# A change to a kernel

A Trainium2 kernel in raw Bass. Each change is traced through the code before it is run; then its result is given, and at the end why.

## The inputs

From the reference program:

~~~python
kernel_name = 'mk_lm_tower_d1_tok_ids768_r4_8b66a6'
~~~

The reference program's inputs, by name, type and shape:

~~~text
x: int32 [4, 512]
L0_tok_emb: float32 [8000, 192]
L0_tok_norm_w: float32 [2, 192]
L0_tok_in_proj_w: float32 [2, 192, 768]
L0_tok_conv_w: float32 [2, 384, 1, 4]
L0_tok_conv_b: float32 [2, 384]
L0_tok_x_proj_w: float32 [2, 384, 44]
L0_tok_dt_proj_w: float32 [2, 12, 384]
L0_tok_dt_proj_b: float32 [2, 384]
L0_tok_A_log: float32 [2, 384, 16]
L0_tok_D: float32 [2, 384]
L0_tok_out_proj_w: float32 [2, 384, 192]
L0_attn_ln_w: float32 [192]
L0_attn_ln_b: float32 [192]
L0_attn_W_in: float32 [13104, 192]
L0_attn_W_dt: float32 [384, 48]
L0_attn_conv_w: float32 [384, 4]
L0_attn_conv_b: float32 [384]
L0_attn_A_log: float32 [384, 16]
L0_attn_Dskip: float32 [384]
L0_attn_dt_bias: float32 [384]
L0_attn_norm_w: float32 [384]
L0_attn_W_res: float32 [384, 192]
L0_attn_W_out: float32 [192, 384]
L0_ffn_w_in: float32 [1024, 192]
L0_ffn_g_in: float32 [192]
L0_ffn_w_out: float32 [192, 512]
L0_ffn_g_out: float32 [512]
~~~

## The kernel

This version passes the check below. Parts that the changes do not touch are left out, as marked.

~~~python
import numpy as np
def build_program(nc, t, out):
    from contextlib import ExitStack
    import concourse.bass as bass
    from concourse import mybir
    f32, bf16, f16 = mybir.dt.float32, mybir.dt.bfloat16, mybir.dt.float16
    i32 = mybir.dt.int32
    ALU, ACT, AX = mybir.AluOpType, mybir.ActivationFunctionType, mybir.AxisListType
    ds = bass.ds
    P = 128
    SEQS, T = t["x"].shape
    VOCAB, DM = t["L0_tok_emb"].shape
    LAYERS, DI, NS = t["L0_tok_A_log"].shape
    K = t["L0_attn_conv_w"].shape[1]
    R = t["L0_tok_dt_proj_w"].shape[1]
    RM = t["L0_attn_W_dt"].shape[1]
    HID = t["L0_ffn_w_out"].shape[1]
    NC = DI // P
    TT = T // P
    HK = DM // 2
# ... lines 21 to 23 left out
    TILES = MIX_TILES + GROUPS * NS
# ... lines 25 to 27 left out
    with ctx:
        ctx.enter_context(nc.allow_non_contiguous_dma(reason="small parameters, one element per partition"))
        used = [0]
        def sb(name, shape, dt):
            n = int(np.prod(shape[1:])) * (4 if dt in (f32, i32) else 2)
            used[0] += (n + 31) // 32 * 32
            return ctx.enter_context(nc.sbuf_tensor(name, list(shape), dt))
        def sem(name):
            return ctx.enter_context(nc.semaphore(name))
        ps = ctx.enter_context(nc.psum_tensor("ps", [P, 8, 512], f32))
        C_BANK, XR_BANK, Z_BANK, DTP_BANK = (4, 7), (5, 6, 5), (6, 6, 6), (5, 6, 5)
        def bank(i, p0=0, p1=P, n=512):
            return ps[p0:p1, i, 0:n]
        h = sb("h", [P, SEQS * TT, DM], f32)
        ident = sb("ident", [P, P], f32)
        ident_b = sb("ident_b", [P, P], bf16)
        ones = sb("ones", [P, P], f32)
# ... lines 45 to 106 left out
        delta2 = sb("delta2", [P, 2, NC, T], f32)
        xdt2 = sb("xdt2", [P, 2, NC, T], f32)
        zs2 = sb("zs2", [P, 2, NC, T], f32)
        decay = sb("decay", [P, 2, NC, T], f32)
        dbu = sb("dbu", [P, 2, NC, T], f32)
        hs = sb("hs", [P, NC, T], f32)
        b_sb = sb("b_sb", [P, 2, T], f32)
        xr_pad = sb("xr_pad", [P, NC, K - 1 + T], f32)
        xc = sb("xc", [P, NC, T], f32)
        sp_e = sb("sp_e", [P, NC, T], f32)
        tokbuf = sb("tokbuf", [P, TT, 2 * P], f32)
        stat = sb("stat", [P, 64], f32)
        A_tok = sb("A_tok", [P, LAYERS, NC, NS], f32)
        cw_tok = sb("cw_tok", [P, LAYERS, NC, K], f32)
        cb_tok = sb("cb_tok", [P, LAYERS, NC], f32)
        D_tok = sb("D_tok", [P, LAYERS, NC], f32)
        dtb_tok = sb("dtb_tok", [P, LAYERS, NC], f32)
        nw_tok = sb("nw_tok", [HK, LAYERS, 2], f32)
        A_mix = sb("A_mix", [P, NC, NS], f32)
        cw_mix = sb("cw_mix", [P, NC, K], f32)
        cb_mix = sb("cb_mix", [P, NC], f32)
        D_mix = sb("D_mix", [P, NC], f32)
        dtb_mix = sb("dtb_mix", [P, NC], f32)
        nw_mix = sb("nw_mix", [P, NC], f32)
        lnp = sb("lnp", [P, 2, 2], f32)
        lnr = sb("lnr", [P, 2, DM], f32)
        sm = sb("sm", [P, 8], f32)
        rmax = sb("rmax", [P, TILES], f32)
        rinv = sb("rinv", [P, 2, NS], f32)
        rraw = sb("rraw", [P, NS], f32)
        scratch = sb("scratch", [P, 64], f32)
# ... lines 138 to 144 stand in the diff
        stages = [buf[:, :, :, :].rearrange("p a c t -> p (a c t)")[:, 0:NS * DM].rearrange("p (n k) -> p n k", n=NS) for buf in (decay, xdt2)]
        scaled_a = dbu[:, :, :, :].rearrange("p a c t -> p (a c t)")[:, 0:NS * P].rearrange("p (n k) -> p n k", n=NS)
        scaled_b = d2.rearrange("p a x -> p (a x)")[:, 0:NS * P].rearrange("p (n k) -> p n k", n=NS)
        delta_m, xdt_m, zs_m, y_m = delta2[:, 0], xdt2[:, 0], zs2[:, 0], zs2[:, 1]
        b_m = delta2[:, 1]
        splits = xdt2[:, 1].rearrange("p c t -> p (c t)").bitcast(f16).rearrange("p (a t) -> p a t", t=T)
        xh0, xl0, xh1, xl1 = splits[:, 0, :], splits[:, 1, :], splits[:, 2, :], splits[0:DM - P, 3, :]
        hlnT = sp_e
# ... lines 153 to 159 stand in the diff
            first = 4 * (k - 2) if isinstance(q, int) and q == 0 else q * NS - (NS - 2 * 4) + 4 * k
            return slice(first, first + n) if isinstance(first, int) else ds(first, n)
        def w_before(q, k):
            return 8 * q - 4 + 2 * k
        def w_groups(eng, body):
            body(0, 0)
            body(1, 1)
            with eng.Fori(0, GROUPS // 2 - 1) as i:
# ... lines 168 to 171 left out
        S = {}
        def s(name):
            if name not in S:
                S[name] = sem(name)
            return S[name]
# ... lines 177 to 181 left out
        def _(sp):
            def load(dst, src, name="par_loaded"):
                if name == "par_loaded":
                    loads[0] += 1
                sp.dma_start(dst, src).then_inc(s(name), 16)
            sp.wait_ge(s("xp_cleared"), 1)
            sp.dma_start(ids[:, :], t["x"].rearrange("b (j p) -> p (b j)", p=P)).then_inc(ids_loaded, 16)
            def tower_weights(it):
                lay = it // SEQS
                if not isinstance(it, int) or it > 0:
                    sp.wait_ge(s("z_done"), NC * it)
                load(in_w[:, :, :], t["L0_tok_in_proj_w"][ds(lay, 1), :, :].rearrange("l (a p) n -> p (l a) n", p=HK), "in_w_loaded")
                if not isinstance(it, int) or it > 0:
                    sp.wait_ge(s("dtp_done"), NC * it)
# ... lines 196 to 200 left out
                if not isinstance(it, int) or it > 0:
                    sp.wait_ge(s("out_done"), it)
                load(out_w[:, :, :], t["L0_tok_out_proj_w"][ds(lay, 1), :, :].rearrange("l (c p) n -> p (l c) n", p=P), "out_w_loaded")
            for l in range(LAYERS):
# ... lines 205 to 209 left out
                load(nw_tok[:, l], t["L0_tok_norm_w"][l].rearrange("(a p) -> p a", p=HK))
            tower_weights(0)
            load(A_mix[:, :, :], t["L0_attn_A_log"].rearrange("(c p) n -> p c n", p=P))
            load(cw_mix[:, :, :], t["L0_attn_conv_w"].rearrange("(c p) k -> p c k", p=P))
            for dst, name in ((cb_mix, "conv_b"), (D_mix, "Dskip"), (dtb_mix, "dt_bias"), (nw_mix, "norm_w")):
                load(dst[:, :], t["L0_attn_" + name].rearrange("(c p) -> p c", p=P))
            for k, name in enumerate(("L0_attn_ln_w", "L0_attn_ln_b")):
                col = t[name].rearrange("(k o) -> k o", o=1)
                load(lnp[:, 0, k:k + 1], col[0:P, :])
                load(lnp[0:DM - P, 1, k:k + 1], col[P:DM, :])
                load(lnp[DM - P:P, 1, k:k + 1], col[P:DM, :])
                load(lnr[:, k, :], t[name].rearrange("(o k) -> o k", o=1).to_broadcast([P, DM]))
            assert loads[0] == N_PAR
            with sp.Fori(1, ITS) as it:
                tower_weights(it)
            sp.wait_ge(s("stage_cleared"), 1)
            load(stages[0][:, 0:2 * NC, :], t["L0_attn_W_in"][0:2 * DI, :].rearrange("(a p) k -> p a k", p=P), "w_staged_even")
            load(stages[0][0:RM, 2 * NC, :], t["L0_attn_W_in"][2 * DI:2 * DI + RM, :], "w_staged_even")
            rows_bc = t["L0_attn_W_in"][2 * DI + RM:, :].rearrange("(g p n) k -> g p n k", p=P, n=NS)
            def stage_group(q, odd):
                if not isinstance(q, int) or q > 1:
                    sp.wait_ge(s("w_scaled"), w_before(q - 1, 0))
                load(stages[odd], rows_bc[ds(q - 1, 1)].rearrange("g p n k -> p (g n) k"), ("w_staged_even", "w_staged_odd")[odd])
            stage_group(1, 1)
            with sp.Fori(0, GROUPS // 2 - 1) as i:
                stage_group(2 * i + 2, 0)
                stage_group(2 * i + 3, 1)
            stage_group(GROUPS, 0)
            sp.wait_ge(s("w_scaled"), w_before(GROUPS, 0))
            load(stages[1][:, 0:NC, :], t["L0_attn_W_res"].rearrange("(c p) k -> p c k", p=P), "small_staged")
# ... lines 240 to 246 stand in the diff
            load(f_g2[:, :], t["L0_ffn_g_out"].rearrange("(o k) -> o k", o=1).to_broadcast([P, HID]), "f_loaded")
            with sp.Fori(0, SEQS) as b:
                sp.wait_ge(s("f_h_added"), b + 1)
                sp.dma_start(out[ds(b, 1)].rearrange("b (j p) k -> p (b j) k", p=P), h[:, ds(b * TT, TT), :]).then_inc(s("stored"), 16)
            sp.wait_ge(s("stored"), 16 * SEQS)
        @block.gpsimd
        def _(pool):
            g = nc.gpsimd
            def held():
                column[0] += 1
                g.tensor_tensor(scratch[:, column[0]:column[0] + 1], consts[:, 0:1], consts[:, 0:1], ALU.mult)
            g.memset(ident[:, :], 0.0)
            g.memset(sel, 0.0)
            pool.drain()
            g.affine_select(out=ident[:, :], in_=ident[:, :], compare_op=ALU.not_equal, fill=1.0,
# ... lines 262 to 266 left out
            g.memset(ones[:, :], 1.0).then_inc(s("consts_made"), 1)
            pool.wait_ge(s("ids_clamped"), 1)
            for j in range(SEQS * TT):
                g.indirect_dma_start(out=h[:, j, :], out_offset=None, in_=t["L0_tok_emb"][:, :],
                                     in_offset=bass.IndirectOffsetOnAxis(ap=ids[:, j:j + 1], axis=0)).then_inc(gathered, 16)
            def softplus_sum(nx):
                pool.wait_ge(s("sp_logs"), nx + 1)
                g.tensor_tensor(sp_r, sp_l, sp_r, ALU.add).then_inc(s("sp_summed"), 1)
            def xdt_product(nx, par):
                pool.drain()
                pool.wait_ge(s("delta_ready"), nx + 1)
                held()
                g.tensor_tensor(xdt2[:, 0].rearrange("p c t -> p (c t)"), d_flat(par), u_flat(par), ALU.mult).then_inc(s("xdt_ready"), 1)
# ... lines 280 to 284 left out
            def unit(it, n):
# ... lines 286 to 288 left out
                g.tensor_tensor(dbu[:, n % 2], xdt2[:, 0], b_sb[:, n % 2:n % 2 + 1, :].to_broadcast([P, NC, T]), ALU.mult)\
# ... lines 290 to 294 left out
            with pool.Fori(0, ITS - 1) as it:
# ... lines 296 to 305 left out
            def scale_group(q, odd):
                pool.wait_ge(s("w_rowmax"), q + 1)
                for k in w_steps(q):
# ... lines 309 to 312 left out
                    inv = rinv[:, odd, rows].rearrange("p (n o) -> p n o", o=1)
                    g.tensor_tensor(scaled_a[:, put, :], stages[odd][:, rows, 0:P], inv.to_broadcast([P, 4, P]), ALU.mult)
                    for k0 in (0, DM - P):
                        last = g.tensor_tensor(scaled_b[:, put, k0:k0 + DM - P], stages[odd][:, rows, P:DM], inv.to_broadcast([P, 4, DM - P]), ALU.mult)
# ... lines 317 to 324 stand in the diff
                        pool.wait_ge(s("m_b_copied"), NC * (NS * b + n) + c + 1)
                        if n >= 2 and c == 0:
                            pool.wait_ge(s("m_scan_done"), NS * b + n - 1)
                        g.tensor_tensor(dbu[:, n % 2, c, :], xdt_m[:, c, :], b_m[:, c, :], ALU.mult).then_inc(s("m_dbu_done"), 1)
            def tile_of(buf, b, j):
                return buf[:, ds(b * TT + j, 1), :].rearrange("p a k -> p (a k)")
            with pool.Fori(0, SEQS) as b:
                for j in range(TT):
                    pool.wait_ge(s("f_y_ready"), TT * b + j + 1)
                    held()
                    g.tensor_tensor(tile_of(f_yg, b, j), f_y[:, j, :], f_g2, ALU.mult).then_inc(s("f_yg_ready"), 1)
        @block.scalar
        def _(act):
            A = nc.scalar.activation
            def held():
                column[0] += 1
                A(scratch[:, column[0]:column[0] + 1], consts[:, 0:1], ACT.Copy)
            act.wait_ge(s("A_clamped"), 1)
            A(A_tok[:, :, :, :], A_tok[:, :, :, :], ACT.Exp)
            A(A_mix[:, :, :], A_mix[:, :, :], ACT.Exp).then_inc(s("A_exp"), 1)
            act.wait_ge(gathered, 16 * SEQS * TT)
            xn = tokbuf
            def p0(nx, b):
                for j in range(TT):
                    A(xn[:, j, 0:DM], h[:, ds(b * TT + j, 1), :].rearrange("p a k -> p (a k)"), ACT.Square, accum_out=stat[:, j:j + 1])
                act.drain()
                A(stat[:, 4:8], stat[:, 0:4], ACT.Sqrt, bias=eps5, scale=1.0 / DM).then_inc(s("rms_rooted"), 1)
            def p1(nx, b):
                act.wait_ge(s("rms_inv"), nx + 1)
                held()
                for j in range(TT):
                    last = A(xn[:, j, 0:DM], h[:, ds(b * TT + j, 1), :].rearrange("p a k -> p (a k)"), ACT.Copy, scale=stat[:, 8 + j:9 + j])
# ... lines 357 to 363 left out
            def p3(nx, c):
                act.wait_ge(s("xr_done"), NC * nx + c + 1)
                A(xr_pad[:, c, K - 1:], bank(XR_BANK[c]), ACT.Copy).then_inc(s("xr_copied"), 1)
            def p4(nx, par, c):
                act.wait_ge(s("z_done"), NC * nx + c + 1)
                held()
                A(zs2[:, ds(par, 1), c, :].rearrange("p a t -> p (a t)"), bank(Z_BANK[c]), ACT.Copy).then_inc(s("z_copied"), 1)
            def silu_u(nx, par):
                act.wait_ge(s("conv_done"), nx + 1)
                held()
                A(u2[:, ds(par, 1), :].rearrange("p a t -> p (a t)"), xc[:, :, :].rearrange("p c t -> p (c t)"), ACT.Silu).then_inc(s("u_ready"), 1)
            def silu_z(par):
                z = zs2[:, ds(par, 1), :, :].rearrange("p a c t -> p (a c t)")
                A(z, z, ACT.Silu).then_inc(s("zs_ready"), 1)
            def p5(nx, par):
                act.wait_ge(s("bc_done"), nx + 1)
                held()
                A(pieces[:, ds(par, 1), :].rearrange("p a t -> p (a t)"), bank(5), ACT.Copy).then_inc(s("pieces_high"), 1)
                A(dtT, bank(5, 0, R), ACT.Copy).then_inc(s("dt_copied"), 1)
            def p6(nx, lay, chunks):
                for c in chunks:
                    act.wait_ge(s("dtp_done"), NC * nx + c + 1)
                    held()
                    bias = dtb_tok[:, ds(lay, 1), c]
                    A(sp_e[:, c, :], bank(DTP_BANK[c]), ACT.Abs, bias=bias)
                    A(sp_r[:, c, :], bank(DTP_BANK[c]), ACT.Relu, bias=bias).then_inc(s("dtp_copied"), 1)
# ... lines 390 to 394 left out
                A(sp_l, sp_e[:, :, :], ACT.Ln, bias=1.0).then_inc(s("sp_logs"), 1)
            def unit(it, par, lay, n):
# ... lines 397 to 401 left out
                A(b_sb[:, n % 2, :], bank(3), ACT.Copy).then_inc(s("b_copied"), 1)
                for c in range(NC):
                    last = A(decay[:, n % 2, c, 1:], delta2[:, ds(par, 1), c, 1:].rearrange("p a t -> p (a t)"), ACT.Exp,
                             scale=A_tok[:, ds(lay, 1), c, n])
                last.then_inc(s("decay_ready"), 1)
            def exp_and_ln():
                nc.scalar.preload_act_table_set("natural_log_exp_and_others")
# ... lines 409 to 418 left out
            with act.Fori(0, ITS - 1) as it:
                nx = it + 1
                b, lay, par, nl, npar = (it + 1) & (SEQS - 1), it // SEQS, it & 1, (it + 1) // SEQS, (it + 1) & 1
# ... lines 422 to 425 left out
                for n in range(2, NS):
# ... lines 427 to 436 left out
                    if n == 9:
# ... lines 438 to 440 left out
                        exp_and_ln()
# ... lines 442 to 456 left out
            def high_parts(q, odd):
                for k in w_steps(q):
                    for i, W in enumerate((WA, WC)):
                        act.wait_ge(s("w_turned"), w_before(q, k) + i + 1)
# ... lines 461 to 497 stand in the diff
                        act.wait_ge(s("m_scan_done"), NS * b + n - 1)
                    for c in range(NC):
                        last = A(decay[:, n % 2, c, 1:], delta_m[:, c, 1:], ACT.Exp, scale=A_mix[:, c, n:n + 1])
                    last.then_inc(s("m_decay_ready"), 1)
                for n in range(NS):
                    decays(n)
                    for c in range(NC):
                        i = NC * (NS * b + n) + c
                        act.wait_ge(s("m_b_done"), i + 1)
                        if n >= 1:
# ... lines 508 to 517 stand in the diff
            A(f_w2T, ps[:, 4:6, 0:2 * DM].rearrange("p a (b n) -> p a b n", b=2), ACT.Copy).then_inc(s("f_wT_ready"), 1)
            act.wait_ge(s("f_stats"), 1)
            A(f_root, f_mv[:, :, 1], ACT.Sqrt, bias=eps5).then_inc(s("f_root1"), 1)
            act.wait_ge(s("f_ms_ready"), 1)
            A(f_root, f_ms, ACT.Sqrt, bias=eps6).then_inc(s("f_root2"), 1)
            for b in range(SEQS):
                act.wait_ge(s("f_turned"), b + 1)
                A(f_xT[:, :, b * T:(b + 1) * T], ps[0:HK, 2 * b:2 * b + 2, :], ACT.Identity, bias=unround[0:HK]).then_inc(s("f_xT_ready"), 1)
            def silu_gate(b, j):
                act.wait_ge(s("f_up_done"), TT * b + j + 1)
                held()
                A(f_s[:, j, :], bank(2 * j + 1), ACT.Silu, scale=f_dq[:, ds(b * TT + j, 1)]).then_inc(s("f_silu"), 1)
            def square(b, j):
                act.wait_ge(s("f_y_ready"), TT * b + j + 1)
                held()
                A(f_s[:, j, :], f_y[:, j, :], ACT.Square, accum_out=f_ss[:, ds(b * TT + j, 1)])
            with act.Fori(0, SEQS) as b:
# ... lines 535 to 540 left out
            A(f_root3, f_ss, ACT.Sqrt, bias=eps6, scale=1.0 / HID).then_inc(s("f_root3"), 1)
            act.wait_ge(s("f_qs2_ready"), 1)
            def quantise(b, j):
                tile = f_yg[:, ds(b * TT + j, 1), :].rearrange("p a k -> p (a k)")
                A(tile, tile, ACT.Identity, scale=f_qs2[:, ds(b * TT + j, 1)], bias=toround).then_inc(s("f_y_rounded"), 1)
            with act.Fori(0, SEQS) as b:
                quantise(b, 0)
                quantise(b, 1)
                for j in range(TT):
# ... lines 550 to 552 left out
                    A(f_yT[:, j, :], bank(j), ACT.Identity, bias=unround).then_inc(s("f_yT_ready"), 1)
        @block.vector
        def _(dve):
# ... lines 556 to 566 left out
            v.tensor_scalar(neg[:, :], idf[:, :], 0.0, float(VOCAB), ALU.is_lt, ALU.mult)
            dve.drain()
            v.tensor_tensor(idf[:, :], idf[:, :], neg[:, :], ALU.add)
# ... lines 570 to 579 left out
            v.tensor_scalar(sm[:, 2:3], sm[:, 0:1], 14.0, None, ALU.mult)
            dve.drain()
            v.tensor_tensor(sm[:, 3:4], sm[:, 2:3], sm[:, 1:2], ALU.add)
            dve.drain()
            v.tensor_scalar(sm[:, 4:5], sm[:, 3:4], 1.0 / 16, TINY, ALU.mult, ALU.max)
            dve.drain()
            v.reciprocal(sm[:, 5:6], sm[:, 4:5])
            dve.drain()
            v.tensor_scalar(lnp[:, :, :], lnp[:, :, :], sm[:, 5:6], None, ALU.mult)
            dve.wait_ge(s("A_exp"), 1)
            v.tensor_scalar(A_tok[:, :, :, :], A_tok[:, :, :, :], -1.0, None, ALU.mult)
            v.tensor_scalar(A_mix[:, :, :], A_mix[:, :, :], -1.0, None, ALU.mult)
            dve.wait_ge(s("ident_made"), 1)
            v.tensor_copy(ident_b[:, :], ident[:, :]).then_inc(s("h_added"), 1)
            dve.drain().then_inc(s("h_added"), 1)
            def flat(buf, par):
                return buf[:, ds(par, 1), :, :].rearrange("p a c t -> p (a c t)")
# ... lines 597 to 613 stand in the diff
                v.tensor_tensor(r1[64:P, :], bank(5, 64, P), pc[64:P, :], ALU.subtract)
                dve.drain()
                v.tensor_copy(pc[64:P, :], r1[64:P, :])
                dve.drain()
                v.tensor_tensor(pc[96:P, :], r1[96:P, :], pc[96:P, :], ALU.subtract).then_inc(s("pieces_ready"), 1)
            def p7(nx, par):
                dve.wait_ge(s("sp_logs"), nx + 1)
                v.tensor_scalar(xc[:, :, :], sp_e[:, :, :], 1.0, -1.0, ALU.add, ALU.add)
                dve.drain()
                v.tensor_tensor(xc[:, :, :], sp_e[:, :, :], xc[:, :, :], ALU.subtract)
                dve.drain()
                dve.wait_ge(s("sp_summed"), nx + 1)
                v.tensor_tensor(flat(delta2, par), sp_r.rearrange("p c t -> p (c t)"), xc[:, :, :].rearrange("p c t -> p (c t)"), ALU.add).then_inc(s("delta_ready"), 1)
            def unit(it, n):
# ... lines 628 to 630 left out
                v.tensor_tensor_scan(hs[:, :, :].rearrange("p c t -> p (c t)"),
                                     decay[:, n % 2].rearrange("p c t -> p (c t)"),
                                     dbu[:, n % 2].rearrange("p c t -> p (c t)"), 0.0, ALU.mult, ALU.add).then_inc(s("scan_done"), 1)
# ... lines 634 to 637 left out
                cb = C_BANK[n % 2]
                v.tensor_tensor(prod[:, n % 2], hs[:, :, :], ps[:, cb:cb + 1, :].to_broadcast([P, NC, T]), ALU.mult).then_inc(s("c_used"), 1)
            def gate(it, lay, par):
# ... lines 641 to 643 left out
                for c in range(NC):
                    v.scalar_tensor_tensor(xc[:, c, :], uu[:, c, :], D_tok[:, ds(lay, 1), c], bank(c), ALU.mult, ALU.add)
                dve.drain()
                v.tensor_tensor(xc[:, :, :], xc[:, :, :], zs2[:, ds(par, 1), :, :].rearrange("p a c t -> p (a c) t"), ALU.mult).then_inc(s("gated"), 1)
            def add_out(name, hb, value_sem, value, b0):
                dve.wait_ge(s(value_sem), value)
                hv = hb.rearrange("p (a j) k -> p a j k", a=2)
                v.tensor_tensor(hv, hv, ps[:, b0:b0 + 2, 0:2 * DM].rearrange("p a (j k) -> p a j k", j=2), ALU.add).then_inc(s(name), 1)
            def hseq(b):
                return h[:, ds(b * TT, TT), :]
# ... lines 654 to 657 left out
            with dve.Fori(0, ITS - 1) as it:
                nx, b, lay, par, nl, npar = it + 1, it & (SEQS - 1), it // SEQS, it & 1, (it + 1) // SEQS, (it + 1) & 1
# ... lines 660 to 677 left out
            add_out("h_added", hseq(SEQS - 1), "out_done", ITS, 5)
            dve.drain()
            v.memset(rmax[:, :], 1.0)
            v.memset(stages[0][:, 2 * NC:MIX_TILES, :], 0.0).then_inc(s("stage_cleared"), 1)
            dve.drain()
            def row_maxima(q, odd):
# ... lines 684 to 686 left out
                v.tensor_reduce(rraw[:, 0:n], stages[odd][:, 0:n, :], AX.X, ALU.max, apply_absolute_value=True)
# ... lines 688 to 690 left out
                v.tensor_scalar(rmax[:, w_tiles(q, w_steps(q)[0], n)], rraw[:, 0:n], sm[:, 4:5], None, ALU.mult)
                v.reciprocal(rinv[:, odd, 0:n], rraw[:, 0:n]).then_inc(s("w_rowmax"), 1)
            def low_parts(q):
                for k in w_steps(q):
                    done = w_before(q, k)
                    for i, (hi, lo, p0) in enumerate(((WA, WB, 0), (WC, WC, 64))):
                        dve.wait_ge(s("w_high"), done + i + 1)
                        hi_part, lo_part = (W[p0:P, w_tiles(q, k), :].rearrange("p a o -> p (a o)") for W in (hi, lo))
                        v.tensor_tensor(lo_part, bank(2 * k + i, p0, P), hi_part, ALU.subtract).then_inc(s("w_low"), 1)
            def scale_ahead(q, odd):
                if not (isinstance(q, int) and q == GROUPS):
                    row_maxima(q + 1, 1 - odd)
                low_parts(q)
            row_maxima(0, 0)
            w_groups(dve, scale_ahead)
# ... lines 706 to 755 stand in the diff
                    dve.wait_ge(s("m_dbu_done"), NC * (NS * b + n + 1))
                    v.tensor_tensor_scan(hs[:, :, :].rearrange("p c t -> p (c t)"),
                                         decay[:, n % 2].rearrange("p c t -> p (c t)"),
                                         dbu[:, n % 2].rearrange("p c t -> p (c t)"), 0.0, ALU.mult, ALU.add).then_inc(s("m_scan_done"), 1)
                    dve.drain()
                    for c in range(NC):
                        tile = MIX_TILES + (NC + c) * NS + n
                        dve.wait_ge(s("m_c_done"), NC * (NS * b + n) + c + 1)
                        v.scalar_tensor_tensor(hs[:, c, :], bank(3 + c), rmax[:, tile:tile + 1], hs[:, c, :], ALU.mult, ALU.mult).then_inc(s("m_c_used"), 1)
# ... lines 765 to 781 stand in the diff
            v.memset(f_w[:, 1:2], 0.0)
            dve.drain()
            v.tensor_reduce(f_w[0:HK, 1:2], f_w2.rearrange("p a k -> p (a k)"), AX.X, ALU.add, apply_absolute_value=True).then_inc(s("f_wsums"), 1)
            with dve.Fori(0, SEQS) as b:
                for j in range(TT):
                    v.bn_stats(f_bn[:, j, :], h[:, ds(b * TT + j, 1), :].rearrange("p a k -> p (a k)"))
                dve.drain()
                for j in range(TT):
                    v.bn_aggr(f_ag[:, j, :], f_bn[:, j, :])
# ... lines 791 to 795 left out
            for i, count in ((0, 2 * HID * DM), (1, HID * DM)):
                v.tensor_scalar(f_w[:, 2 + i:3 + i], ps[:, 6, i:i + 1], 1.0 / count, 1e-5, ALU.mult, ALU.max)
            dve.drain()
            v.reciprocal(f_w[:, 4:6], f_w[:, 2:4])
            dve.drain()
            weights = ((f_q1, f_w1, 0, P), (f_q2, f_w2, 1, HK))
            for q, w, i, n in weights:
                v.tensor_scalar(q, w, f_w[0:n, 4 + i:5 + i], 1.0, ALU.mult, ALU.min)
            dve.drain()
            for q, w, i, n in weights:
                v.tensor_scalar(q, q, -1.0, ROUND, ALU.max, ALU.add)
            dve.drain()
            for q, w, i, n in weights:
                v.tensor_scalar(q, q, ROUND, None, ALU.subtract)
            dve.drain().then_inc(s("f_ternary"), 1)
            dve.wait_ge(s("f_root1"), 1)
            v.reciprocal(f_rstd, f_root)
# ... lines 813 to 815 left out
            v.tensor_tensor(f_ms, f_ms, f_rstd, ALU.mult).then_inc(s("f_ms_ready"), 1)
# ... lines 817 to 868 left out
            def add_down(b, j):
                hj = h[:, ds(b * TT + j, 1), :].rearrange("p a k -> p (a k)")
# ... lines 871 to 881 left out
        def _(pe):
            mm, tr = nc.tensor.matmul, nc.tensor.transpose
# ... lines 884 to 889 left out
            def in_proj(nx, half, c):
# ... lines 891 to 894 left out
                if half == 0 and c == 2:
                    pe.wait_ge(s("xr_copied"), NC * nx + 1)
                if half == 1 and c == 0:
                    pe.wait_ge(s("xr_copied"), NC * nx + 2)
# ... lines 899 to 904 left out
            def bc_proj(nx, par):
                pe.wait_ge(s("u_ready"), nx + 1)
                pe.wait_ge(s("xr_copied"), NC * (nx + 1))
# ... lines 908 to 912 left out
            def delta_proj(nx, c):
# ... lines 914 to 920 left out
                mm(bank(DTP_BANK[c]), dt_w[:, c * P:(c + 1) * P], dtT, start=True, stop=True).then_inc(s("dtp_done"), 1)
# ... lines 922 to 928 left out
            def spread_b(it, par, n):
                if n >= 1:
                    pe.wait_ge(s("b_copied"), NS * it + n)
                mm(bank(3), sel[:, n, :], pieces_of(par), start=True, stop=True).then_inc(s("b_spread"), 1)
            def spread_c(it, par, n):
                if n >= 2:
                    pe.wait_ge(s("c_used"), NS * it + n - 1)
                mm(bank(C_BANK[n % 2]), sel[:, NS + n, :], pieces_of(par), start=True, stop=True).then_inc(s("c_spread"), 1)
# ... lines 937 to 949 left out
            def project_out(src, w, name, b0):
                for j in range(TT):
                    for c in range(NC):
                        last = mm(ps[:, b0 + j // 2, (j % 2) * DM:(j % 2 + 1) * DM], src[:, c, j * P:(j + 1) * P], w[:, c, :], start=c == 0, stop=c == NC - 1)
                last.then_inc(s(name), 1)
# ... lines 955 to 1019 left out
            def turn(q, odd):
                for k in w_steps(q):
                    pe.wait_ge(s("w_scaled"), w_before(q, k) + 2)
                    if not isinstance(q, int) or w_before(q - 1, k) >= 0:
                        pe.wait_ge(s("w_low"), w_before(q - 1, k) + 2)
                    for i, part_ in enumerate((scaled_a, scaled_b)):
                        for r in range(4):
                            last = tr(bank(2 * k + i)[:, r * P:(r + 1) * P], part_[:, 4 * k + r, :], ident[:, :])
                        last.then_inc(s("w_turned"), 1)
# ... lines 1029 to 1037 stand in the diff
                    tr(ps[:, 2 + c, a * HK:(a + 1) * HK], wo[:, a, c * P:(c + 1) * P], ident[0:HK, 0:HK])
            for c in range(NC):
# ... lines 1040 to 1068 stand in the diff
                        if n >= 1:
                            pe.wait_ge(s("m_b_copied"), i - NC + 1)
                        wide(bank(c), MIX_TILES + c * NS + n).then_inc(s("m_b_done"), 1)
                def c_rows(n):
                    for c in range(NC):
                        i = NC * (NS * b + n) + c
# ... lines 1075 to 1097 stand in the diff
            pe.wait_ge(s("f_ternary"), 1)
            for a in range(2):
                for r in range(2 * HID // P):
                    tr(ps[0:HK, 2 * a + r // 4, (r % 4) * P:(r % 4 + 1) * P], f_q1[:, r, a * HK:(a + 1) * HK], ident[:, :])
            for r in range(HID // P):
                for a in range(2):
                    last = tr(ps[:, 4 + r // 2, (r % 2) * DM + a * HK:(r % 2) * DM + (a + 1) * HK], f_q2[:, a, r * P:(r + 1) * P], ident[0:HK, 0:HK])
            last.then_inc(s("f_wT_psum"), 1)
            pe.wait_ge(s("f_wT_ready"), 1)
            for b in range(SEQS):
                pe.wait_ge(s("f_q_ready"), b + 1)
                for a in range(2):
                    for j in range(TT):
                        last = tr(ps[0:HK, 2 * b + a, j * P:(j + 1) * P], f_x[:, b * TT + j, a * HK:(a + 1) * HK], ident[:, :])
                last.then_inc(s("f_turned"), 1)
            pe.wait_ge(s("f_xT_ready"), SEQS)
            with pe.Fori(0, SEQS) as b:
                for j in range(TT):
                    pe.wait_ge(s("f_bank_free"), TT * b + j + 1)
                    for half in range(2):
                        for a in range(2):
                            last = mm(bank(2 * j + half), f_xT[:, a, ds((b * TT + j) * P, P)], f_w1T[:, a, half * HID:(half + 1) * HID], start=a == 0, stop=a == 1)
                    last.then_inc(s("f_up_done"), 1)
            def turn_y(b, j):
                pe.wait_ge(s("f_yq_ready"), TT * b + j + 1)
                for r in range(HID // P):
                    last = tr(bank(j)[:, r * P:(r + 1) * P], f_y[:, j, r * P:(r + 1) * P], ident[:, :])
                last.then_inc(s("f_y_turned"), 1)
            def down(b, j):
                pe.wait_ge(s("f_yT_ready"), TT * b + j + 1)
                for r in range(HID // P):
                    last = mm(bank(4 + j, n=DM), f_yT[:, j, r * P:(r + 1) * P], f_w2T[:, r, :], start=r == 0, stop=r == HID // P - 1)
# ... lines 1130 to 1142 left out
    for name, value in inputs.items():
# ... lines 1144 to 1150 left out
~~~

## The check

Each version is built for the chip and then run in the instruction-level simulator with its race detector on. The run must end, and the outputs must be finite and agree with the reference within bounds. A version can fail by a data race, a semaphore race, a deadlock, NaN or inf, wrong values, a read of memory that it has not written, or a refusal by the build. The simulator fills memory that was never written with NaN and refuses most reads of bytes that still belong to an earlier tile.

## Change 1, to the kernel above

~~~diff
--- before.py
+++ after.py
@@ -138,7 +138,7 @@
         column = [-1]
         consts = sb("consts", [P, 4], f32)
         eps5, eps6, unround, toround = (consts[:, i:i + 1] for i in range(4))
-        wresT = sb("wresT", [HK, 2, DI], f32)
+        wcomb = sb("wcomb", [HK, 2, DM], f32)
         wdtT = sb("wdtT", [RM, DI], f32)
         woutT = sb("woutT", [P, NC, DM], f32)
         d2 = delta2[:, :, :, :].rearrange("p a c t -> p a (c t)")
@@ -153,7 +153,8 @@
         dthT = sp_e[0:RM, 2, :]
         hln = b_sb[:, :, :].rearrange("p a t -> p (a t)")[:, 0:TT * DM].rearrange("p (j k) -> p j k", j=TT)
         xnf, e_m, r_m, l_m = hs[:, 0:2, :], dbu[:, 0], dbu[:, 1], hs[:, :, :]
-        sq_m, rt_m, rinv_m = dbu[:, 0], dbu[:, 1, 0, :], dbu[:, 1, 1, :]
+        sq_m = dbu[:, 0]
+        M_DTP_BANK, M_Z_BANK = (3, 7, 2), (0, 1, 6)
         def w_steps(q):
             return range(2, 4) if isinstance(q, int) and q == 0 else range(4)
         def w_tiles(q, k, n=4):
@@ -240,7 +241,7 @@
             load(stages[1][0:HK, NC:NC + 4, :].rearrange("p a k -> p (a k)").rearrange("p (a n) -> p a n", a=2),
                  t["L0_attn_W_out"].rearrange("(a p) n -> p a n", p=HK), "small_staged")
             load(stages[1][:, NC + 4, 0:NC * RM].rearrange("p (c r) -> p c r", c=NC), t["L0_attn_W_dt"].rearrange("(c p) r -> p c r", p=P), "small_staged")
-            sp.wait_ge(s("m_res_done"), SEQS)
+            sp.wait_ge(s("m_out_done"), SEQS)
             load(f_w1[:, :, :], t["L0_ffn_w_in"].rearrange("(a p) k -> p a k", p=P), "f_loaded")
             load(f_w2[:, :, :], t["L0_ffn_w_out"].rearrange("(a p) n -> p a n", p=HK), "f_loaded")
             load(f_g1[:, :], t["L0_ffn_g_in"].rearrange("(o k) -> o k", o=1).to_broadcast([P, DM]), "f_loaded")
@@ -317,8 +318,20 @@
                     last.then_inc(s("w_scaled"), 2)
             w_groups(pool, scale_group)
             with pool.Fori(0, SEQS) as b:
+                tap = xdt_m[:, 0, :]
+                c = NC - 1
+                pool.wait_ge(s("m_u_copied"), NC * (b + 1))
+                held()
+                g.tensor_scalar(xc[:, c, :], xr_pad[:, c, K - 1:], cw_mix[:, c, K - 1:K], cb_mix[:, c:c + 1], ALU.mult, ALU.add)
+                for k in range(K - 2, -1, -1):
+                    pool.drain()
+                    g.tensor_scalar(tap, xr_pad[:, c, k:k + T], cw_mix[:, c, k:k + 1], None, ALU.mult)
+                    pool.drain()
+                    last = g.tensor_tensor(xc[:, c, :], xc[:, c, :], tap, ALU.add)
+                last.then_inc(s("m_conv_tail"), 1)
+                pool.drain()
                 pool.wait_ge(s("m_delta_ready"), b + 1)
-                g.tensor_tensor(xdt_m, delta_m, xc[:, :, :], ALU.mult).then_inc(s("m_xdt_ready"), 1)
+                g.tensor_tensor(xdt_m, delta_m, xc[:, :, :], ALU.mult)
                 pool.drain()
                 for n in range(NS):
                     for c in range(NC):
@@ -461,37 +474,46 @@
                         A(W[:, w_tiles(q, k), :].rearrange("p a o -> p (a o)"), bank(2 * k + i), ACT.Copy).then_inc(s("w_high"), 1)
             w_groups(act, high_parts)
             act.wait_ge(s("small_turned"), 1)
-            A(wresT[:, :, :], ps[0:HK, 0:2, 0:DI], ACT.Copy)
             A(woutT[:, :, :], ps[:, 2:5, 0:DM], ACT.Copy)
             A(wdtT[:, :], ps[0:RM, 5, 0:DI], ACT.Copy).then_inc(s("small_copied"), 1)
+            act.wait_ge(s("m_combined"), 1)
+            A(wcomb[:, :, :], bank(0, 0, HK, 2 * DM).rearrange("p (a k) -> p a k", a=2), ACT.Copy)
+            for c in range(NC):
+                last = A(woutT[:, c, :], woutT[:, c, :], ACT.Copy, scale=nw_mix[:, c:c + 1])
+            last.then_inc(s("m_weights_ready"), 1)
+            def m_roots(nb):
+                act.wait_ge(s("m_stats1"), nb + 1)
+                A(stat[:, 40:44], stat[:, 33:41:2], ACT.Sqrt, bias=eps5).then_inc(s("m_root1"), 1)
+                act.wait_ge(s("m_stats2"), nb + 1)
+                A(stat[:, 40:44], stat[:, 48:52], ACT.Sqrt, bias=eps5).then_inc(s("m_root2"), 1)
+            m_roots(0)
             with act.Fori(0, SEQS) as b:
-                act.wait_ge(s("m_stats1"), b + 1)
-                A(stat[:, 40:44], stat[:, 33:41:2], ACT.Sqrt, bias=eps5).then_inc(s("m_root1"), 1)
-                act.wait_ge(s("m_stats2"), b + 1)
-                A(stat[:, 40:44], stat[:, 33:41:2], ACT.Sqrt, bias=eps5).then_inc(s("m_root2"), 1)
+                exp_and_ln()
                 act.wait_ge(s("m_turned"), b + 1)
-                A(hlnT[0:HK, 0:2, :], ps[0:HK, 0:2, :], ACT.Copy)
                 for a in range(2):
                     A(xnf[:, a, :], bank(2 + a), ACT.Identity, scale=lnp[:, a, 0:1], bias=lnp[:, a, 1:2])
                 act.drain()
                 A(xh0, xnf[:, 0, :], ACT.Copy)
                 A(xh1, xnf[:, 1, :], ACT.Copy).then_inc(s("m_high"), 1)
+                act.wait_ge(s("m_hln_turned"), b + 1)
+                A(hlnT[0:HK, 0:2, :], ps[0:HK, 0:2, :], ACT.Copy).then_inc(s("m_hlnT_ready"), 1)
+                act.wait_ge(s("m_dth_done"), b + 1)
+                A(dthT, bank(2, 0, RM), ACT.Copy, scale=rmax[0:RM, 2 * NC:2 * NC + 1]).then_inc(s("m_dth_copied"), 1)
                 for c in range(NC):
                     act.wait_ge(s("m_u_done"), NC * b + c + 1)
                     A(xr_pad[:, c, K - 1:], bank(4 + c), ACT.Copy, scale=rmax[:, NC + c:NC + c + 1]).then_inc(s("m_u_copied"), 1)
-                act.wait_ge(s("m_z_done"), b + 1)
                 for c in range(NC):
-                    A(zs_m[:, c, :], bank((7, 0, 1)[c]), ACT.Silu, scale=rmax[:, c:c + 1])
-                A(dthT, bank(2, 0, RM), ACT.Copy, scale=rmax[0:RM, 2 * NC:2 * NC + 1]).then_inc(s("m_dth_copied"), 1)
-                act.wait_ge(s("m_dtp_done"), b + 1)
-                for c in range(NC):
+                    act.wait_ge(s("m_dtp_done"), NC * b + c + 1)
                     bias = dtb_mix[:, c:c + 1]
-                    A(e_m[:, c, :], bank(3 + c), ACT.Abs, bias=bias)
-                    A(r_m[:, c, :], bank(3 + c), ACT.Relu, bias=bias)
+                    A(e_m[:, c, :], bank(M_DTP_BANK[c]), ACT.Abs, bias=bias)
+                    A(r_m[:, c, :], bank(M_DTP_BANK[c]), ACT.Relu, bias=bias).then_inc(s("m_dtp_copied"), 1)
                 act.drain()
-                A(e_m, e_m, ACT.Exp, scale=-1.0)
+                A(e_m, e_m, ACT.Exp, scale=-1.0).then_inc(s("m_exps"), 1)
                 act.drain()
                 A(l_m, e_m, ACT.Ln, bias=1.0).then_inc(s("m_logs"), 1)
+                for c in range(NC):
+                    act.wait_ge(s("m_z_done"), NC * b + c + 1)
+                    A(zs_m[:, c, :], bank(M_Z_BANK[c]), ACT.Copy, scale=rmax[:, c:c + 1]).then_inc(s("m_z_copied"), 1)
                 act.wait_ge(s("m_delta_ready"), b + 1)
                 def decays(n):
                     if n >= 2:
@@ -508,10 +530,13 @@
                             act.wait_ge(s("m_dbu_done"), i - NC + 1)
                         tile = MIX_TILES + c * NS + n
                         A(b_m[:, c, :], bank(c), ACT.Copy, scale=rmax[:, tile:tile + 1]).then_inc(s("m_b_copied"), 1)
+                act.drain()
+                A(zs_m, zs_m, ACT.Silu).then_inc(s("m_zs_ready"), 1)
                 act.wait_ge(s("m_gated"), b + 1)
                 A(sq_m, hs[:, :, :], ACT.Square).then_inc(s("m_squared"), 1)
+                m_roots(b + 1)
                 act.wait_ge(s("m_mean_done"), b + 1)
-                A(rt_m, bank(6), ACT.Sqrt, bias=eps6, scale=1.0 / DI).then_inc(s("m_root3"), 1)
+                A(stat[:, 52:56], bank(5, n=TT), ACT.Sqrt, bias=eps6, scale=1.0 / DI).then_inc(s("m_root3"), 1)
             act.wait_ge(s("f_wT_psum"), 1)
             for a in range(2):
                 A(f_w1T[:, a, :], ps[0:HK, 2 * a:2 * a + 2, :].rearrange("p a b -> p (a b)"), ACT.Copy)
@@ -597,17 +622,17 @@
             def p1(nx):
                 dve.wait_ge(s("rms_rooted"), nx + 1)
                 v.reciprocal(stat[:, 8:12], stat[:, 4:8]).then_inc(s("rms_inv"), 1)
-            def conv(cw, cb, name, value):
-                for c in range(NC):
+            def conv(chunks, cw, cb, copied, value):
+                dve.wait_ge(s(copied), value)
+                for c in range(chunks):
                     v.tensor_scalar(xc[:, c, :], xr_pad[:, c, K - 1:], cw(c, K - 1), cb(c), ALU.mult, ALU.add)
                 for k in range(K - 2, -1, -1):
                     dve.drain()
-                    for c in range(NC):
+                    for c in range(chunks):
                         last = v.scalar_tensor_tensor(xc[:, c, :], xr_pad[:, c, k:k + T], cw(c, k), xc[:, c, :], ALU.mult, ALU.add)
-                last.then_inc(s(name), 1)
+                return last
             def p4(nx, lay):
-                dve.wait_ge(s("xr_copied"), NC * (nx + 1))
-                conv(lambda c, k: cw_tok[:, ds(lay, 1), c, k], lambda c: cb_tok[:, ds(lay, 1), c], "conv_done", nx)
+                conv(NC, lambda c, k: cw_tok[:, ds(lay, 1), c, k], lambda c: cb_tok[:, ds(lay, 1), c], "xr_copied", NC * (nx + 1)).then_inc(s("conv_done"), 1)
             def p6(nx, par):
                 pc = pieces[:, ds(par, 1), :].rearrange("p a t -> p (a t)")
                 dve.wait_ge(s("pieces_high"), nx + 1)
@@ -706,50 +731,55 @@
             dve.wait_ge(s("small_copied"), 1)
             v.memset(decay[:, :, :, 0:1], 0.0)
             dve.drain()
-            def layer_stats(src):
-                for j in range(TT):
-                    v.bn_stats(stat[:, 6 * j:6 * j + 6], src(j))
-                dve.drain()
-                for j in range(TT):
-                    last = v.bn_aggr(stat[:, 32 + 2 * j:34 + 2 * j], stat[:, 6 * j:6 * j + 6])
-                return last
-            with dve.Fori(0, SEQS) as b:
+            def normalise(nb, b):
                 def hj(j):
                     return h[:, ds(b * TT + j, 1), :].rearrange("p a k -> p (a k)")
-                layer_stats(hj).then_inc(s("m_stats1"), 1)
-                dve.wait_ge(s("m_root1"), b + 1)
+                variance = stat[:, 33:41:2]
+                for j in range(TT):
+                    v.bn_stats(stat[:, 6 * j:6 * j + 6], hj(j))
+                dve.drain()
+                for j in range(TT):
+                    last = v.bn_aggr(stat[:, 32 + 2 * j:34 + 2 * j], stat[:, 6 * j:6 * j + 6])
+                last.then_inc(s("m_stats1"), 1)
+                dve.wait_ge(s("m_root1"), nb + 1)
                 v.reciprocal(stat[:, 44:48], stat[:, 40:44])
                 dve.drain()
+                v.tensor_tensor(stat[:, 48:52], variance, stat[:, 44:48], ALU.mult)
+                dve.drain()
+                v.tensor_tensor(stat[:, 48:52], stat[:, 48:52], stat[:, 44:48], ALU.mult).then_inc(s("m_stats2"), 1)
                 for j in range(TT):
                     v.tensor_scalar(hln[:, j, :], hj(j), stat[:, 32 + 2 * j:33 + 2 * j], stat[:, 44 + j:45 + j], ALU.subtract, ALU.mult)
                 dve.drain()
-                layer_stats(lambda j: hln[:, j, :]).then_inc(s("m_stats2"), 1)
-                dve.wait_ge(s("m_root2"), b + 1)
-                v.reciprocal(stat[:, 44:48], stat[:, 40:44])
+                dve.wait_ge(s("m_root2"), nb + 1)
+                v.reciprocal(stat[:, 40:44], stat[:, 40:44])
                 dve.drain()
                 for j in range(TT):
                     for d0, s0, w in ((0, 0, DM), (DM, P, DM - P)):
-                        last = v.tensor_scalar(tokbuf[:, j, d0:d0 + w], hln[:, j, s0:s0 + w], stat[:, 32 + 2 * j:33 + 2 * j], stat[:, 44 + j:45 + j],
-                                               ALU.subtract, ALU.mult)
+                        last = v.tensor_scalar(tokbuf[:, j, d0:d0 + w], hln[:, j, s0:s0 + w], stat[:, 40 + j:41 + j], None, ALU.mult)
                 last.then_inc(s("m_xhat_ready"), 1)
+            normalise(0, 0)
+            with dve.Fori(0, SEQS) as b:
                 dve.wait_ge(s("m_high"), b + 1)
                 v.tensor_tensor(xl0, xnf[:, 0, :], xh0, ALU.subtract)
                 v.tensor_tensor(xl1, xnf[0:DM - P, 1, :], xh1[0:DM - P, :], ALU.subtract).then_inc(s("m_low"), 1)
-                dve.wait_ge(s("m_u_copied"), NC * (b + 1))
-                conv(lambda c, k: cw_mix[:, c, k:k + 1], lambda c: cb_mix[:, c:c + 1], "m_conv_done", b)
-                dve.drain()
+                conv(NC - 1, lambda c, k: cw_mix[:, c, k:k + 1], lambda c: cb_mix[:, c:c + 1], "m_u_copied", NC * b + NC - 1)
+                dve.wait_ge(s("m_exps"), b + 1)
+                v.tensor_scalar(delta_m, e_m, 1.0, -1.0, ALU.add, ALU.add)
+                dve.drain()
+                v.tensor_tensor(delta_m, e_m, delta_m, ALU.subtract)
+                dve.drain()
+                v.tensor_tensor(delta_m, r_m, delta_m, ALU.add)
+                dve.drain()
+                dve.wait_ge(s("m_logs"), b + 1)
+                v.tensor_tensor(delta_m, l_m, delta_m, ALU.add)
+                dve.drain()
+                v.tensor_scalar(delta_m, delta_m, 0.0001, 1.0, ALU.max, ALU.min).then_inc(s("m_delta_ready"), 1)
+                dve.wait_ge(s("m_res_done"), b + 1)
+                hv = hseq(b).rearrange("p (a j) k -> p a j k", a=2)
+                v.tensor_tensor(hv, hv, ps[:, 4:6, 0:2 * DM].rearrange("p a (j k) -> p a j k", j=2), ALU.add).then_inc(s("m_res_added"), 1)
+                dve.wait_ge(s("m_conv_tail"), b + 1)
                 for c in range(NC):
                     v.tensor_scalar(y_m[:, c, :], xc[:, c, :], D_mix[:, c:c + 1], None, ALU.mult)
-                dve.wait_ge(s("m_logs"), b + 1)
-                v.tensor_scalar(delta_m, e_m, 1.0, -1.0, ALU.add, ALU.add)
-                dve.drain()
-                v.tensor_tensor(delta_m, e_m, delta_m, ALU.subtract)
-                dve.drain()
-                v.tensor_tensor(delta_m, l_m, delta_m, ALU.add)
-                dve.drain()
-                v.tensor_tensor(delta_m, r_m, delta_m, ALU.add)
-                dve.drain()
-                v.tensor_scalar(delta_m, delta_m, 0.0001, 1.0, ALU.max, ALU.min).then_inc(s("m_delta_ready"), 1)
                 for n in range(NS):
                     dve.drain()
                     dve.wait_ge(s("m_decay_ready"), NS * b + n + 1)
@@ -765,17 +795,17 @@
                     dve.drain()
                     v.tensor_tensor(y_m, y_m, hs[:, :, :], ALU.add)
                 dve.drain()
+                dve.wait_ge(s("m_zs_ready"), b + 1)
                 v.tensor_tensor(hs[:, :, :], y_m, zs_m, ALU.mult).then_inc(s("m_gated"), 1)
-                dve.drain()
+                normalise(b + 1, (b + 1) & (SEQS - 1))
                 dve.wait_ge(s("m_root3"), b + 1)
-                v.reciprocal(rinv_m, rt_m)
-                for c in range(NC):
-                    dve.drain()
-                    v.scalar_tensor_tensor(hs[:, c, :], hs[:, c, :], nw_mix[:, c:c + 1], rinv_m, ALU.mult, ALU.mult)
-                dve.drain()
-                dve.wait_ge(s("m_res_done"), b + 1)
-                v.tensor_tensor(hs[:, :, :], hs[:, :, :], ps[:, 3:6, :], ALU.add).then_inc(s("m_mixed"), 1)
-                add_out("m_h_added", hseq(b), "m_out_done", b + 1, 0)
+                v.reciprocal(stat[:, 56:60], stat[:, 52:56])
+                dve.drain()
+                dve.wait_ge(s("m_out_done"), b + 1)
+                for j in range(TT):
+                    hj = h[:, ds(b * TT + j, 1), :].rearrange("p a k -> p (a k)")
+                    last = v.scalar_tensor_tensor(hj, ps[:, 6 + j // 2, (j % 2) * DM:(j % 2 + 1) * DM], stat[:, 56 + j:57 + j], hj, ALU.mult, ALU.add)
+                last.then_inc(s("m_h_added"), 1)
                 dve.drain()
             dve.wait_ge(s("f_loaded"), 64)
             v.tensor_reduce(f_w[:, 0:1], f_w1.rearrange("p a k -> p (a k)"), AX.X, ALU.add, apply_absolute_value=True)
@@ -1029,9 +1059,6 @@
             w_groups(pe, turn)
             pe.wait_ge(s("small_staged"), 16 * 3)
             pe.wait_ge(s("w_low"), w_before(GROUPS + 1, 0))
-            for c in range(NC):
-                for a in range(2):
-                    tr(ps[0:HK, a, c * P:(c + 1) * P], stages[1][:, c, a * HK:(a + 1) * HK], ident[:, :])
             wo = stages[1][0:HK, NC:NC + 4, :].rearrange("p a k -> p (a k)").rearrange("p (a n) -> p a n", a=2)
             for c in range(NC):
                 for a in range(2):
@@ -1040,29 +1067,44 @@
                 last = tr(ps[0:RM, 5, c * P:(c + 1) * P], stages[1][:, NC + 4, c * RM:(c + 1) * RM], ident[:, :])
             last.then_inc(s("small_turned"), 1)
             pe.wait_ge(s("small_copied"), 1)
+            for a in range(2):
+                for c in range(NC):
+                    last = mm(bank(0, 0, HK)[:, a * DM:(a + 1) * DM], stages[1][:, c, a * HK:(a + 1) * HK], woutT[:, c, :], start=c == 0, stop=c == NC - 1)
+            last.then_inc(s("m_combined"), 1)
+            pe.wait_ge(s("m_weights_ready"), 1)
             def wide(out_ap, tile, m=P):
                 mm(out_ap, WA[:, tile, 0:m], xh0, start=True, stop=False)
                 mm(out_ap, WA[:, tile, 0:m], xl0, start=False, stop=False)
                 mm(out_ap, WB[:, tile, 0:m], xh0, start=False, stop=False)
                 mm(out_ap, WC[:, tile, 0:m], xh1, start=False, stop=False)
                 return mm(out_ap, WC[0:DM - P, tile, 0:m], xl1, start=False, stop=True)
+            def turn_tokens(nb):
+                pe.wait_ge(s("m_xhat_ready"), nb + 1)
+                for a in range(2):
+                    for j in range(TT):
+                        last = tr(bank(2 + a)[:, j * P:(j + 1) * P], tokbuf[:, j, a * P:(a + 1) * P], ident[:, :])
+                last.then_inc(s("m_turned"), 1)
+                for a in range(2):
+                    for j in range(TT):
+                        last = tr(ps[0:HK, a, j * P:(j + 1) * P], hln[:, j, a * HK:(a + 1) * HK], ident[:, :])
+                last.then_inc(s("m_hln_turned"), 1)
+            turn_tokens(0)
             with pe.Fori(0, SEQS) as b:
-                pe.wait_ge(s("m_xhat_ready"), b + 1)
-                for j in range(TT):
-                    for a in range(2):
-                        tr(ps[0:HK, a, j * P:(j + 1) * P], hln[:, j, a * HK:(a + 1) * HK], ident[:, :])
-                        last = tr(ps[:, 2 + a, j * P:(j + 1) * P], tokbuf[:, j, a * P:(a + 1) * P], ident[:, :])
-                last.then_inc(s("m_turned"), 1)
                 pe.wait_ge(s("m_low"), b + 1)
+                wide(bank(2, 0, RM), 2 * NC, RM).then_inc(s("m_dth_done"), 1)
                 for c in range(NC):
                     wide(bank(4 + c), NC + c).then_inc(s("m_u_done"), 1)
-                for c in range(NC):
-                    wide(bank((7, 0, 1)[c]), c)
-                wide(bank(2, 0, RM), 2 * NC, RM).then_inc(s("m_z_done"), 1)
                 pe.wait_ge(s("m_dth_copied"), b + 1)
                 for c in range(NC):
-                    last = mm(bank(3 + c), wdtT[:, c * P:(c + 1) * P], dthT, start=True, stop=True)
-                last.then_inc(s("m_dtp_done"), 1)
+                    mm(bank(M_DTP_BANK[c]), wdtT[:, c * P:(c + 1) * P], dthT, start=True, stop=True).then_inc(s("m_dtp_done"), 1)
+                pe.wait_ge(s("m_hlnT_ready"), b + 1)
+                pe.wait_ge(s("m_u_copied"), NC * (b + 1))
+                for c in range(NC):
+                    wide(bank(M_Z_BANK[c]), c).then_inc(s("m_z_done"), 1)
+                for j in range(TT):
+                    for a in range(2):
+                        last = mm(ps[:, 4 + j // 2, (j % 2) * DM:(j % 2 + 1) * DM], hlnT[0:HK, a, j * P:(j + 1) * P], wcomb[:, a, :], start=a == 0, stop=a == 1)
+                last.then_inc(s("m_res_done"), 1)
                 def b_rows(n):
                     for c in range(NC):
                         i = NC * (NS * b + n) + c
@@ -1075,23 +1117,23 @@
                         if n >= 1:
                             pe.wait_ge(s("m_c_used"), i - NC + 1)
                         wide(bank(3 + c), MIX_TILES + (NC + c) * NS + n).then_inc(s("m_c_done"), 1)
+                pe.wait_ge(s("m_dtp_copied"), NC * (b + 1))
+                pe.wait_ge(s("m_z_copied"), NC * (b + 1))
                 b_rows(0)
-                pe.wait_ge(s("m_logs"), b + 1)
                 for n in range(NS):
                     if n + 1 < NS:
                         b_rows(n + 1)
+                    if n == 0:
+                        pe.wait_ge(s("m_res_added"), b + 1)
                     c_rows(n)
+                pe.wait_ge(s("m_gated"), b + 1)
+                project_out(hs, woutT, "m_out_done", 6)
                 pe.wait_ge(s("m_squared"), b + 1)
-                for c in range(NC):
-                    last = mm(bank(6), ones[:, :], sq_m[:, c, :], start=c == 0, stop=c == NC - 1)
+                for j in range(TT):
+                    for c in range(NC):
+                        last = mm(bank(5)[:, j:j + 1], sq_m[:, c, j * P:(j + 1) * P], ones[:, 0:1], start=c == 0, stop=c == NC - 1)
                 last.then_inc(s("m_mean_done"), 1)
-                pe.wait_ge(s("m_c_used"), NC * NS * (b + 1))
-                for c in range(NC):
-                    for a in range(2):
-                        last = mm(bank(3 + c), wresT[:, a, c * P:(c + 1) * P], hlnT[0:HK, a, :], start=a == 0, stop=a == 1)
-                last.then_inc(s("m_res_done"), 1)
-                pe.wait_ge(s("m_mixed"), b + 1)
-                project_out(hs, woutT, "m_out_done", 0)
+                turn_tokens(b + 1)
                 pe.wait_ge(s("m_h_added"), b + 1)
             pe.wait_ge(s("f_wsums"), 1)
             mm(ps[:, 6, 0:2], ones[:, :], f_w[:, 0:2], start=True, stop=True).then_inc(s("f_wmean"), 1)
~~~

### Trace

1. Hunks in order.
- Allocation: `wresT` [HK,2,DI] becomes `wcomb` [HK,2,DM].
- Aliases: `rt_m`, `rinv_m` go; bank tuples (3,7,2) and (0,1,6) appear.
- SP: the FFN loads wait on `m_out_done` instead of `m_res_done`.
- Pool: it takes the convolution of chunk 2, with `tap` in `xdt_m[:,0]` and `m_conv_tail`; `m_xdt_ready` goes.
- ACT: `wcomb` copy, in-place `woutT` scaling, `m_roots`, split semaphores, Silu at the end, stat[52:56].
- DVE: `conv` takes a chunk count, `normalise` runs one sequence ahead, the residual goes into `h` early, and the last add is scaled per token.
- PE: combined weight in bank 0, `turn_tokens`, new bank plan.

2. Algebra. Is (norm(y)·nw + hln·Wresᵀ)·Woutᵀ kept? `wcomb` sums `stages[1][:, c, a*HK:(a+1)*HK]` against the unscaled `woutT[:, c, :]` over c, which is Wresᵀ·Woutᵀ. The inputs reshape as P=128, and the code's layout needs NC chunks of DI, HK=DM/2 and TT=4. `woutT` is then scaled by `nw_mix` per channel, and the root per token moves to the end. Tokens lie on partitions both in `project_out` and in `bank(5)[:, j:j+1]` (128 tokens by one column), so stat[56+j] matches. The second variance, var·rstd², is the variance of `hln`, whose mean is zero up to rounding. The algebra holds.

3. Setup order. PE reads `woutT` after `small_copied`; ACT overwrites it only after `m_combined`; PE proceeds at `m_weights_ready`. Bank 0 is read by ACT before that increment, so `turn_tokens(0)` may write it. `stages[1]` is xdt2; its first overwriter is ACT's `xh0`, behind `m_combined`. `nw_mix` belongs to the parameter loads; ACT had waited on `A_clamped`, whose producing DVE lines are left out. The same batch feeds A_mix, so nothing printed contradicts the order.

4. Banks, trip b. `m_low` implies `m_high`, hence ACT has read banks 2 and 3. PE writes 2 (dth), 4,5,6 (u), then after `m_dth_copied` 3,7,2. Bank 7 was last read by DVE before `m_h_added` of the preceding trip, which PE awaits at the loop end. z goes to 0,1,6 after `m_hlnT_ready` (0,1 read) and `m_u_copied` ≥ 3(b+1) (6 read). The residual goes to 4,5 after the same wait. `b_rows(0)` writes 0,1,2 behind `m_dtp_copied` and `m_z_copied`; `c_rows(0)` writes 3,4,5 behind `m_res_added`. Each bank has its reader closed.

5. Banks at the end of a trip. `m_gated` follows `m_zs_ready`, which follows all ACT reads of 0–2, and follows DVE's reads of 3–5. `project_out` writes 6,7; the mean writes 5; `turn_tokens(b+1)` writes 2,3,0,1. Several groups with start=True share banks 4, 5, 6 and 7: does a later start damage an earlier sum? Each group finishes before the next begins, and the Trainium skill's PSUM page says `first_mm` clears bits, not data. Closed.

6. Can project_out in 6,7 meet a reader? ACT's z copy of 6 and dtp copy of 7 were awaited before `b_rows(0)`. DVE reads 6,7 after `m_out_done`, while PE is in 5 and 0–3. ACT reads bank 5 after `m_mean_done`; PE's next write of 5 is u, after `m_h_added`, which follows `m_root3`. No conflict.

7. SBUF aliases in hs and dbu. `xnf` is hs[:,0:2], written after `m_turned`(b+1); PE issued `project_out` before those transposes and matmuls complete in program order per the skill's TensorE page. ACT's own Square is earlier too: PE waits for its `m_squared` before `turn_tokens(b+1)`. `l_m` overwrites hs after `m_dtp_done`, which needs `m_low`, so DVE's reads of xnf are over. `e_m`/`r_m` overwrite dbu after `m_dtp_done`; PE's mean over `sq_m` precedes it. Pool's dbu[0], dbu[1] writes need `xdt`, behind `m_delta_ready`, which follows DVE's last read of e_m, r_m and ACT's Ln (`m_logs`). Sound.

8. Pool convolution. Reads of xr_pad wait `m_u_copied` ≥ 3, 6, ..., 12, all chunks. `tap` overwrites xdt_m[:,0], last read by Pool in the earlier trip, and ACT's u copies of the new trip come after that trip's `m_gated`. Each dependent pair has a drain, and every core keeps its own partitions. DVE computes xc chunks 0,1 after 3b+2 copies; the drain after the first delta instruction completes the chain before `m_delta_ready`, which Pool awaits before reading all xc. DVE reads xc[:,2] only after `m_conv_tail`. Operands are SBUF f32 with [P,1] scalars, legal on Pool. `held()` takes one more of 64 scratch columns; the total depends on left-out calls.

9. Removed `m_xdt_ready`: does a consumer remain? None is printed. Reuse of xc and delta_m is ordered by `m_dbu_done`.

10. normalise ahead. In trip b DVE rewrites hln and tokbuf for b+1. PE's reads of them for b ended before `m_res_done`, which DVE awaited, since the residual matmuls follow the transposes. Columns: ACT's first root writes 40:44, DVE reads them and only then raises `m_stats2`, so the second root cannot overwrite early. 48:52 is read by ACT before `m_root2`. 52:60 and 0:52 are disjoint. h of sequence b+1 is untouched by trip b; at b=3 the index wraps to 0, whose results are unused and whose reads are DVE's own.

11. Deadlock? At the end: DVE normalise needs `m_root1`(b+2); ACT gives it after Square, which needs only `m_gated`. PE's mean needs `m_squared`; `turn_tokens` needs DVE's xhat, which needs ACT's roots only. ACT then waits `m_mean_done`; DVE waits `m_root3` and `m_out_done`. At the start: ACT's z copies follow `m_logs`; PE's z needs only hlnT and u. PE waits `m_res_added`, which DVE gives after `m_delta_ready`, with nothing from c_rows. At n=0, `b_rows(1)` needs ACT's copies, which need decays(0) and `b_rows(0)`, and PE issues `b_rows(0)` first. No cycle. The extra `m_turned`(5) is simply not consumed.

12. ACT gate. zs_m is written by Copy after the preceding gate's `m_gated`, then Silu after a drain; DVE waits `m_zs_ready`. `exp_and_ln()` restores the log/exp set each trip, with lines 409-418 left out.

13. SP loads. `m_out_done`=4 comes after the last `wide`, residual and project_out. Still live are dbu[:,0], tokbuf, hln and stat. Where f_w1, f_w2, f_g1, f_g2 lie is left out, so an overlap cannot be shown. The same holds for FFN scratch beside the final, unused `turn_tokens(SEQS)`. Moving the wait past the now early `m_res_done` does keep the W tiles safe.

14. Legality: the final DVE instruction has one PSUM tensor and one SBUF tensor; ACT reads four columns of bank 5; `wcomb` is smaller than `wresT`. DVE's `delta_m` sum is only reordered.

15. Weighing. No fault follows from the printed lines. The riskiest new access is the early residual in banks 4,5 beside c_rows, closed by `pe.wait_ge(s("m_res_added"), b + 1)`. The remaining doubt is the unseen placement of the FFN buffers against the dead last normalise. A pass is forecast.

Verdict before the run: it passes the check (chance of passing: 77 in 100).

### Result

The version passed the check.

## Why change 1 passed

A near version failed with a data race:

~~~text
RaceCondition: Single-core race (core 0)
WRITE(delta2) without proper synchronization with prior op READ(delta2) which is Pool instruction #265, but this WRITE is only synchronized with Pool instructions through #258.
Prior Instruction I-574 :  PL TensorTensor out=[dt.float32@xc_set+1024:[[1536, 128], [1, 512]]] in=[dt.float32@xc_set+1024:[[1536, 128], [1, 512]], dt.float32@delta2_set+1536:[[3072, 128], [1, 512]]] op=AluOpType.add  update:S[m_conv_tail]++1
[cut]
~~~

From that version to this one:

~~~diff
--- before.py
+++ after.py
@@ -319,7 +319,8 @@
             w_groups(pool, scale_group)
             with pool.Fori(0, SEQS) as b:
-                tap = b_m[:, 0, :]
+                tap = xdt_m[:, 0, :]
                 c = NC - 1
                 pool.wait_ge(s("m_u_copied"), NC * (b + 1))
+                held()
                 g.tensor_scalar(xc[:, c, :], xr_pad[:, c, K - 1:], cw_mix[:, c, K - 1:K], cb_mix[:, c:c + 1], ALU.mult, ALU.add)
                 for k in range(K - 2, -1, -1):
~~~

The easiest thing to break was the scratch for Pool's convolution of chunk 2. The near version used `tap = b_m[:, 0, :]`, and `b_m = delta2[:, 1]`. The message's prior read is that convolution's last add: its output is `xc_set+1024`, chunk 2, its second input is `delta2_set+1536`, which is `delta2[:, 1, 0]`, and it raises `m_conv_tail`.

The unnamed writer is likely ACT's `A(b_m[:, c, :], bank(c), ACT.Copy, ...)` at n = 0, c = 0. It waits for `m_b_done` and, earlier, `m_delta_ready`. DVE raises `m_delta_ready` before its own `dve.wait_ge(s("m_conv_tail"), b + 1)`, and the `m_dbu_done` wait applies only from n = 1. Nothing therefore orders that copy after Pool's read.

The kept line is `tap = xdt_m[:, 0, :]`. Among the printed lines only Pool touches `xdt_m` in this loop, and `pool.drain()` separates the last tap read from the full `xdt_m` product. In the first trip `m_u_copied` comes after PE's use of `stages[1]`, the same buffer. The rule, that an engine's write to a reused scratch buffer needs a wait or, on the same engine, an explicit drain that puts it behind the last reader, comes from the message and the code. The near diff also adds `held()`; the message does not involve it, and its separate effect was not run.

On a chip. No chip run of this version is shown, and a pass in the simulator leaves that open.

The trace in hindsight. The forecast was right. Step 8 decided it: it placed `tap` in `xdt_m[:,0]` behind Pool's earlier reads and the drains, though it did not check that no other engine writes there in the loop. Step 15 ranked the PSUM residual as riskiest; the near run failed on the tap.

Step 13 is false in "Still live are dbu[:,0], tokbuf, hln and stat": `hs` belongs there too, because `project_out` waits only for `m_gated`, so `m_out_done` can precede the end of ACT's Square of `hs`.

Steps 3, 8 and 13 rest partly on left-out lines: the wait for the parameter loads, the scratch columns, the FFN buffers. The pass settles those doubts for the check only.

To carry over. When work moves to another engine and borrows a scratch slice, list every engine that writes that slice in the same loop, and check that a wait or, on the same engine, an explicit drain puts the first such write behind the borrower's last read, including the first step, where a guard like `n >= 1` skips the wait.
